# A change to a kernel

A Trainium2 kernel in Tile. Each change is traced through the code before it is run; then its result is given, and at the end why.

## The inputs

From the reference program:

~~~python
kernel_name = 'mk_cond_seq_d1_seqx_r2_8b4419'
_drawn_inputs = setup_inputs
def setup_inputs(seed: int=0):
    np.random.seed(seed)
    _w = jnp.asarray
    def _rec_inputs():
        import jax
        import jax.numpy as jnp
        _rk = jax.random.key(seed)
        x = -0.0003929 + 0.9999 * jax.random.normal(jax.random.fold_in(_rk, 1), (4, 1024, 512), jnp.float32)
        _lenS = 1024 - jax.random.randint(jax.random.fold_in(_rk, 7), (4,), 0, max(1, 1024 // 4) + 1, jnp.int32)
        _lenS2 = 1024 - jax.random.randint(jax.random.fold_in(_rk, 8), (4,), 0, max(1, 1024 // 4) + 1, jnp.int32)
        cond_256 = -0.0209273 + 1.04763 * jax.random.normal(jax.random.fold_in(_rk, 11), (4, 128), jnp.float32)
        return (x, cond_256)
    x, cond_256 = _rec_inputs()
    def _L0_cond_setup():
        import jax, jax.numpy as jnp
        import numpy as np
        EPS = 1e-06
        def act_quant(x):
            scale = 127.0 / jnp.clip(jnp.max(jnp.abs(x), axis=-1, keepdims=True), 1e-05, None)
            return jnp.clip(jnp.round(x * scale), -128.0, 127.0) / scale
        def weight_quant(w):
            scale = 1.0 / jnp.clip(jnp.mean(jnp.abs(w)), 1e-05, None)
            return jnp.clip(jnp.round(w * scale), -1.0, 1.0) / scale
        key = jax.random.key(seed)
        k0, k1, k2, k3, k4 = jax.random.split(key, 5)
        B, S, D, FF, C = (4, 2048, 512, 2048, 128)
        return {'x': jax.random.normal(k0, (B, S, D), jnp.float32), 'cond': jax.random.normal(k1, (B, C), jnp.float32), 'norm_w': jax.random.normal(k2, (D, C), jnp.float32) * 0.02, 'up_w': jax.random.normal(k3, (2 * FF, D), jnp.float32) * 0.02, 'down_w': jax.random.normal(k4, (D, FF), jnp.float32) * 0.02}
    _L0_cond_all = _L0_cond_setup()
    _L0_cond_in = {k: v for k, v in _L0_cond_all.items() if k in ('norm_w', 'up_w', 'down_w')}
    del _L0_cond_all
    return {'x': x, 'cond_256': cond_256, 'L0_cond_norm_w': _L0_cond_in['norm_w'], 'L0_cond_up_w': _L0_cond_in['up_w'], 'L0_cond_down_w': _L0_cond_in['down_w']}
def setup_inputs(seed=0):
    import zlib
    import numpy as np
    out = dict(_drawn_inputs(seed))
    spreads = {}
    factors = {}
    for name, (base, spread) in spreads.items():
        noise = np.random.default_rng([zlib.crc32(name.encode()), seed]).standard_normal(out[name].shape)
        drawn = base * np.exp(spread * noise) if base else spread * noise
        out[name] = jnp.asarray(drawn.astype(out[name].dtype))
    for name, factor in factors.items():
        out[name] = (out[name] * factor).astype(out[name].dtype)
    return out
~~~

## The kernel

This version passes the check below. Parts that the changes do not touch are left out, as marked.

~~~python
from contextlib import ExitStack
from itertools import islice, zip_longest
import concourse.bass as bass
import concourse.tile as tile
from concourse import bass_isa, mybir
from concourse.masks import make_identity
from concourse._compat import with_exitstack
F32 = mybir.dt.float32
F16 = mybir.dt.float16
BF16 = mybir.dt.bfloat16
F8 = mybir.dt.float8e4
I32 = mybir.dt.int32
# ... lines 13 to 16 left out
P = 128
# ... lines 18 to 20 left out
W_UP = 2.0**12
# ... lines 22 to 39 left out
):
    nc = tc.nc
    PE, ACT, DVE, POOL, SP = nc.tensor, nc.scalar, nc.vector, nc.gpsimd, nc.sync
    B, S, D = x.shape
    C = cond.shape[1]
    FF = down_w.shape[1]
    TOK = 512
    HALF = D // 2
    NA = TOK // P
    NK = D // P
    NJ = FF // P
    xf = x.flatten_outer_dims()
    of = out.flatten_outer_dims()
    xv = xf.rearrange("(b h a r) d -> b a r h d", b=B, h=2, a=NA)
    cpool = ctx.enter_context(tc.tile_pool(name="const", bufs=1))
    sm = ctx.enter_context(tc.tile_pool(name="small", bufs=2))
    wpool = ctx.enter_context(tc.tile_pool(name="work", bufs=2))
    psum = ctx.enter_context(tc.tile_pool(name="psum", bufs=2, space=PSUM))
    ident = cpool.tile([P, P], F32, name="ident")
    neghalf = cpool.tile([P, 4], F32, name="neghalf")
    DVE.memset(neghalf, -0.5)
    undo = cpool.tile([P, 8], F32, name="undo")
    undo_up = undo[:, :2]
    DVE.memset(undo_up, 1.0 / W_UP)
# ... lines 64 to 66 left out
    DVE.memset(w_pow[:, :, 1], 0.5 * 2.0**-100 / W_UP)
    unmagic = cpool.tile([P, 1], F32, name="unmagic")
    DVE.memset(unmagic, -MAGIC)
    one = cpool.tile([P, 2], F32, name="one")
    one, down_x = one[:, 0:1], one[:, 1:2]
    DVE.memset(one, 1.0)
    DVE.memset(down_x, 1.0 / X_UP)
    ones = one.to_broadcast([P, P])
    R = cpool.tile([P, 2, NA * 2048], F32, name="R")
# ... lines 76 to 80 left out
    SXY = cpool.tile([P, 2, 7, 2, HALF], F16, name="SXY")
    s_dram = tc.dram_tile([NJ, P, 7 * 2 * HALF], F16, name="s_dram")
    col, row = H[:, 8, 0, :32], H[:, 8, 0, 32:64]
    DVE.memset(col[:, 0:1], 0.0)
    for n in (1, 2, 4, 8, 16):
        DVE.tensor_scalar(col[:, n : 2 * n], col[:, :n], float(n), None, ALU.add)
    DVE.transpose(row, col)
    DVE.memset(ident, 0.0)
    for n in range(0, P, 32):
        c = slice(n, n + 32)
        DVE.tensor_tensor(ident[c, c], row[c], col[c], ALU.is_equal)
    warm = H[:, 9, 0].bitcast(F16)[:, :TOK]
    DVE.memset(warm, 0.0)
    am_dram = tc.dram_tile([B, 2 * TOK], F32, name="am_dram")
    rows_dram = tc.dram_tile([NK * B, P], F32, name="rows_dram")
    def t_view(b):
        v = R[:, b % 2].bitcast(F16)[:, : NA * C_ALL * 2 * HALF]
        return v.rearrange("p (a c l k t) -> p a c l k t", a=NA, c=C_ALL, l=2, k=2)
    def q_view(b):
        v = R[:, b % 2].bitcast(BF16)
        return v.rearrange("p (a h j t) -> p a h j t", a=NA, h=2, j=NJ)
    def m_view(b, h):
        return R[:, b % 2, M_AT + TOK * h : M_AT + TOK * (h + 1)]
    XP = R[:, 0, 0:4096].bitcast(F16)
    XP = XP.rearrange("p (l k t) -> p l k t", l=2, k=NK)
    S_more = R[:, 0, 4096 : 4096 + 7 * HALF].bitcast(F16).rearrange(
        "p (c w f) -> p c w f", c=7, w=2
    )
    A21 = R[:, 0, 6144 : 6144 + 768].bitcast(F16).rearrange("p (n w f) -> p n w f", n=3, w=2)
    FAST = NJ - 11
    T0 = wd.bitcast(F16).rearrange("p a b c d -> p (a b c d)")
    T0 = T0.rearrange("p (c l k t) -> p c l k t", c=4, l=2, k=2)
    KEPT = 3
    TURNED = range(NJ - KEPT, NJ)
    LATER = [NJ - 2, NJ - 1, NJ - 3, *range(NJ - KEPT)]
    def block(g):
        return g if g < NJ else LATER[g % NJ]
    def s_tile(g):
        if NJ <= g < NJ + KEPT:
            return s_tile(block(g))
        if g >= NJ:
            return SXY[:, (g + 1) % 2]
        return S_more if g % 3 == 2 else SXY[:, g % 3]
    def h_slots(g, n=1):
        s = g % NSLOT
        return H[:, s : s + n]
    def pow2_floor(t):
        ti = t.bitcast(I32)
        m = emask[: t.shape[0], : t.shape[-1]]
        DVE.tensor_tensor(ti, ti, m, ALU.bitwise_and)
    def bank(tag, bufs, shape=None, name=None):
        return psum.tile(shape or [P, TOK], F32, name=name or tag, tag=tag, bufs=bufs)
    def po_bank(name, shape=None):
        return bank("po", 3, shape, name)
    scT5 = cpool.tile([P, NK + 1, B], F32, name="scT")
    scT = scT5[:, :NK]
    DVE.memset(scT5[:, NK], 1e-30)
    dx = cpool.tile([P, B], F32, name="dx")
# ... lines 139 to 165 stand in the diff
            mx, v.rearrange("p k b -> p b k"), AX.X, ALU.max, apply_absolute_value=True
        )
        return mx
    def cond_over(mx, b0, b1, tag):
        pm = bank(tag, {"po": 3}.get(tag, 2), [B, P], f"pm_{b0}")[: b1 - b0]
        PE.transpose(pm, mx, ident)
        return pm
    def cond_range_steps(pm, b0, b1):
        n = b1 - b0
        dg = sm.tile([B, B], F32, name=f"dg_{b0}", tag="dg")[:n, :n]
        yield dg
        d4 = sm.tile([B, 1], F32, name=f"d4_{b0}", tag="d4")[:n]
        DVE.tensor_reduce(d4, pm, AX.X, ALU.max)
        yield
        pow2_floor(d4)
        yield
        DVE.tensor_scalar(dg, ident[:n, :n], d4, 1.0 / X_UP, ALU.mult, ALU.mult)
# ... lines 183 to 194 stand in the diff
        in_turn(steps)
        return dg
    def cond_spread(dg, b0, b1, tag):
        n = b1 - b0
        pd = bank(tag, {"po": 3}.get(tag, 2), [P, B], f"pd_{b0}")[:, :n]
        PE.matmul(pd, ones[:n, :], dg, start=True, stop=True)
# ... lines 201 to 208 stand in the diff
        PE.transpose(pr, scT.rearrange("p k b -> p (k b)"), ident)
        return pr
    def cond_rows_copy(pr):
        rows = sm.tile([NK * B, P], F32, name="rows", bufs=1)
        DVE.tensor_copy(rows, pr)
        return rows
    def cond_load_scale(b):
        sc = wpool.tile([P, D], F32, name=f"sc_{b}", tag="sc", bufs=1)
        SP.dma_start(
            out=sc.rearrange("p (k q) -> p k q", k=NK),
            in_=rows_dram.rearrange("(k b) q -> b k q", b=B)[b].partition_broadcast(P),
        )
        return sc
    def cond_bring(b, sc):
        DVE.tensor_scalar(sc, sc, ux[:, b : b + 1], None, ALU.mult)
    sw = cpool.tile([P, NJ, 2], F32, name="sw")
    sg0 = sm.tile([P, NJ, 2], F32, name="sg_0", tag="sg")
    up_v = up_w.rearrange("(t j p) d -> j p t d", t=2, p=P)
    W_SLOT = {1: 12, 2: 13, 0: 14}
    W_EARLY = {3: 11, 4: 6, 5: 7, 6: 9, 7: 10, 8: 11}
    ROW_SLOT = {2: 16, 3: 8, 4: 15, 5: 16}
    iv = {}
    pw = {}
    W_HERE = {9: 3584, 10: 4608, 11: 5632, 12: 7168}
    def wn(j):
        if j in W_HERE:
            return R[:, 1, W_HERE[j] : W_HERE[j] + 2 * D].rearrange("p (t d) -> p t d", t=2)
        return H[:, W_EARLY.get(j, W_SLOT[j % 3])]
    sf = H[:, 17].rearrange("p t (n f) -> p (t n) f", n=2)
    def w_load(j, ts=(1, 0)):
        if j > 2:
            SP.dma_start(out=wn(j), in_=up_v[j])
            return
        for t in ts:
            SP.dma_start(out=wn(j)[:, t], in_=up_v[j][:, t])
    BY_SUM = 3
    def row_place(j):
        return H[:, ROW_SLOT.get(j, 15 + j % 2)]
    def w_largest(j, t0=0, t1=2):
        t = slice(t0, t1)
        am = sm.tile([P, 2], F32, name=f"wam_{j}_{t0}", tag="wam")[:, t]
        if j >= BY_SUM:
            for n in range(2):
                jk = row_place(j).bitcast(F16)[:, n, :D]
                ACT.activation(
                    jk, wn(j)[:, n], AF.Abs, scale=0.5 / W_UP, accum_out=am[:, n : n + 1]
                )
# ... lines 256 to 261 stand in the diff
            DVE.tensor_tensor(w_pow[:, :, 0].bitcast(I32), am.bitcast(I32), emask, ALU.bitwise_and)
            yield
            DVE.tensor_reduce(sw[:, j], w_pow, AX.X, ALU.max)
        else:
            pow2_floor(am)
            yield
            DVE.scalar_tensor_tensor(sw[:, j, t], am, 2.0**-100, undo_up[:, t], ALU.max, ALU.mult)
        yield
        if j not in iv:
            iv[j] = sm.tile([P, 2], F32, name=f"iv_{j}", tag="iv", bufs=3)
        DVE.reciprocal(iv[j][:, t], sw[:, j, t])
    def in_turn(*steps):
        for _ in zip_longest(*steps):
            pass
    def w_factor(j, am, t0=0, t1=2):
        in_turn(w_factor_steps(j, am, t0, t1))
    def w_range(j, t0=0, t1=2):
        w_factor(j, w_largest(j, t0, t1), t0, t1)
    def w_gain(j):
        if j < 3:
            DVE.tensor_tensor(sg0[:, j, :], sw[:, j, :], dx[:, 0:1].to_broadcast([P, 2]), ALU.mult)
        elif j % 2 == 0 or j == NJ - 1:
            c = slice(j - 1, j + 1)
            ACT.activation(sg0[:, c], sw[:, c], AF.Copy, scale=dx[:, 0:1])
    ROWS = 2
    LATE = 6
    def w_scale(j, ts=(1, 0), eng=None):
        eng = eng or (ACT if j >= ROWS else POOL)
        for t in ts:
            w, r = wn(j)[:, t], iv[j][:, t : t + 1]
            if eng is ACT:
                ACT.activation(w, w, AF.Copy, scale=r)
            else:
                eng.tensor_scalar(w, w, r, 1.0, ALU.mult, ALU.mult)
    def w_turn(j, banks=None, ts=(1, 0)):
        if j not in pw:
            pw[j] = banks or [po_bank(f"pw_{j}_{t}") for t in (1, 0)]
        for t in ts:
            n = 1 - t
            for k in range(NK):
                PE.transpose(
                    pw[j][n][:, k * P : (k + 1) * P], wn(j)[:, t, k * P : (k + 1) * P], ident
                )
# ... lines 305 to 307 left out
    def w_split(j):
        c = slice(int(j >= FAST), 4)
        n = row_place(j).bitcast(F16).rearrange("p t (n w f) -> p (t n) w f", n=2, w=2)
        return n[:, c], wn(j).rearrange("p t (n f) -> p (t n) f", n=2)[:, c]
# ... lines 312 to 317 left out
    def w_rows_turn(j):
        n, _ = w_split(j)
        SP.dma_start_transpose(
# ... lines 321 to 339 left out
    def s_sum(j, n, eng=POOL):
        v = wn(j).rearrange("p t (n f) -> p t n f", n=2)
        a11, a12, a21, a22 = v[:, 1, 0], v[:, 1, 1], v[:, 0, 0], v[:, 0, 1]
        o, m, l, op = (
            (0, a21, a22, ALU.add), (2, a11, a21, ALU.subtract),
# ... lines 345 to 348 left out
    def s_parts(j):
        if j >= FAST:
            if j not in s_rows:
                s_rows[j] = [
                    wpool.tile([P, 2, 2, HALF], F16, name=f"s_rows_{j}_{n}", tag="xr") for n in range(2)
# ... lines 354 to 361 left out
    def s_low(j, n, eng=POOL):
        s, f = s_parts(j)[n]
        eng.tensor_tensor(s[:, :, 1], f, s[:, :, 0], ALU.subtract)
    def s_spill(j, n):
# ... lines 366 to 374 left out
        SP.dma_start(
# ... lines 376 to 378 left out
    def s_turn(j, n):
        SP.dma_start_transpose(
# ... lines 381 to 383 left out
    def s_load(g, c0, c1, turn=False):
        s, d = s_tile(g)[:, c0:c1], s_dram[block(g), :, c0 * 2 * HALF : c1 * 2 * HALF]
        if turn and block(g) not in TURNED:
            SP.dma_start_transpose(s.rearrange("p c w (k f) -> p (c w k) f", k=2), d)
        else:
            SP.dma_start(out=s.rearrange("p c w f -> p (c w f)"), in_=d)
# ... lines 390 to 398 left out
    wsum = cpool.tile([P, 2 * NK], F32, name="wsum")
    HF = FF // 2
    ND = 2 * NK
    D_HERE = 6
    dn = {}
    tn = {}
    def d_part(n):
        if n in (6, 7) and n not in dn:
            return R[:, 1, (n - 6) * HF : (n - 5) * HF]
# ... lines 408 to 410 left out
    def d_load(n):
        c, u, _ = d_at(n)
        SP.dma_start(out=d_part(n), in_=down_w[c * P : (c + 1) * P, u * HF : (u + 1) * HF])
    def d_sum(n):
        jk = wpool.tile([P, HF], BF16, name=f"djk_{n}", tag="gm" if n >= D_HERE else "sc", bufs=1)
        ACT.activation(jk, d_part(n), AF.Abs, accum_out=wsum[:, n : n + 1])
    def d_total():
        DVE.tensor_reduce(wmean, wsum, AX.X, ALU.add)
        POOL.partition_all_reduce(wmean, wmean, P, bass_isa.ReduceOp.add)
    def d_mean():
        DVE.tensor_scalar(wmean, wmean, 1.0 / (D * FF), 1e-5, ALU.mult, ALU.max)
        DVE.reciprocal(wsc, wmean)
    D_WD = {3: 2, 4: 1, 5: 3}
    def d_fetch(n):
# ... lines 425 to 427 left out
        else:
            tag = {0: "xn", 1: "xt", 2: "nx", 6: "xn", 7: "nx"}[n]
            dn[n] = wpool.tile([P, HF], F32, name=f"dn_{n}", tag=tag, bufs=1)
# ... lines 431 to 449 left out
    def rsqrt(ssq, rs, eng=POOL):
        eng.tensor_scalar(ssq, ssq, 1.0 / D, EPS, ALU.mult, ALU.add)
        POOL.tensor_tensor(rs, ssq, neghalf[:, : rs.shape[-1]], ALU.pow)
    class Tokens:
        def __init__(self, b, a, at=None, nx_at=None):
            self.b, self.a = b, a
            if at is None:
                if b == 1 and a % 2:
                    v = wpool.tile([P, 2 * TOK], F32, name=f"xa_{b}_{a}", tag="am", bufs=1)
                    self.xn = v.rearrange("p (h d) -> p h d", h=2)
                else:
                    self.xn = wpool.tile([P, 2, D], F32, name=f"xn_{b}_{a}", tag="xn", bufs=1)
                self.xt = wpool.tile([P, 4, HALF], F32, name=f"xt_{b}_{a}", tag="xt", bufs=1)
# ... lines 463 to 468 left out
        def load(self):
            SP.dma_start(out=self.xn, in_=xv[self.b, self.a])
        def square(self, h):
            b, a = self.b, self.a
            if self.ssq is None:
                self.ssq = sm.tile([P, 2], F32, name=f"ssq_{b}_{a}", tag="ssq")
            jk = self.xt.rearrange("p (h n) d -> p h (n d)", h=2)
            ACT.activation(
                jk[:, h], self.xn[:, h], AF.Square, accum_out=self.ssq[:, h : h + 1]
            )
        def root(self):
            self.rs = sm.tile([P, 2], F32, name=f"rs_{self.b}_{self.a}", tag="rs")
            rsqrt(self.ssq, self.rs)
        def norm(self):
            self.square(0)
            self.square(1)
            self.root()
        def scale(self, sc, h):
            xn, r = self.xn[:, h], self.rs[:, h : h + 1]
            if self.b == 1:
                DVE.scalar_tensor_tensor(xn, xn, r, sc, ALU.mult, ALU.mult)
            else:
                ACT.activation(xn, xn, AF.Copy, scale=r)
                POOL.tensor_tensor(xn, xn, sc, ALU.mult)
        def sum(self, n, eng=POOL):
# ... lines 494 to 496 left out
            o, m, l, op = (
                (3, b22, b12, ALU.subtract), (1, b12, b11, ALU.subtract),
                (2, xt[:, 3], b11, ALU.add), (0, b21, xt[:, 2], ALU.subtract),
            )[n]
            eng.tensor_tensor(xt[:, o], m, l, op)
        def scale_and_sum(self, sc):
            for h in range(2):
                self.scale(sc, h)
# ... lines 505 to 513 left out
        def place(self):
            if self.nx_at is None and self.b == 1 and self.a:
                self.nx = toks[0].nx
            elif self.nx_at is None:
                self.nx = wpool.tile(
                    [P, C_ALL, 2, HALF], F16, name=f"nx_{self.b}_{self.a}", tag="nx", bufs=1
                )
            else:
                v = h_slots(self.nx_at, 2).bitcast(F16).rearrange("p s h t -> p (s h t)")
# ... lines 523 to 533 left out
        def turn(self, part=None):
            c = slice(0, C_ALL) if part is None else (slice(0, 2), slice(2, 3), slice(3, 7))[part]
            SP.dma_start_transpose(
# ... lines 537 to 550 left out
    def product(c, g, ps, start, stop):
        s = s_tile(g)[:, PLACE[c]]
        s = s.rearrange("p w (k f) -> p w k f", k=2)
        o = ps.rearrange("p (a t) -> p a t", t=P)
        for n, (w, l, k) in enumerate(TERMS):
            PE.matmul(
# ... lines 557 to 560 left out
    def plain(j, t, h, ps):
# ... lines 562 to 564 left out
        terms = [(w, 1 - w, k) for k in range(NK) for w in (1, 0)]
        high = [(0, 0, k) for k in range(NK)]
        terms = high + terms if j < 2 else terms + high
        for n, (w, l, k) in enumerate(terms):
            PE.matmul(
                ps, a[k // 2][:, w, k % 2, :], XP[:, l, k, h * TOK : (h + 1) * TOK],
# ... lines 571 to 573 left out
    def t0_whole(m, k0, h, eng=DVE):
        v = XP[:, :, k0 : k0 + 2, h * TOK : (h + 1) * TOK]
        eng.tensor_tensor(TMP[m], v[:, 0], v[:, 1], ALU.add)
# ... lines 577 to 583 left out
    def gains(b):
        sg[b] = sm.tile([P, NJ, 2], F32, name=f"sg_{b}", tag="sg")
        DVE.tensor_scalar(sg[b], sw, dx[:, b : b + 1], None, ALU.mult)
    def gain(g, t):
        return sg[g // NJ][:, block(g), t : t + 1]
    def h_half(g, h):
        if g >= NJ and g % NJ in (2, 3):
            g ^= 1
        return h_slots(g)[:, 0, h]
    def nothing():
        pass
    WHOLE = 4
    halves = {}
    def half_gate(j, h):
        tag = ("po", 3) if j == WHOLE else ("A", 2) if h or j == 1 else ("B", 1)
        halves[j, h] = [bank(*tag, name=f"pg_{j}_{h}")]
        plain(j, 1, h, halves[j, h][0])
    def half_gelu(j, h):
        t1 = wpool.tile([P, TOK], F32, name=f"g_{j}_{h}", tag="t1")
        ACT.activation(t1, halves[j, h][0], AF.Gelu, scale=gain(j, 1))
        halves[j, h].append(t1)
    def half_value(j, h):
        tag = ("po", 3) if j == WHOLE and not h else ("E", 2)
        halves[j, h].append(bank(*tag, name=f"pv_{j}_{h}"))
        plain(j, 0, h, halves[j, h][-1])
    def half_out(j, h):
# ... lines 610 to 619 stand in the diff
            if n in between:
                between[n]()
            a = [gate[:, 0], gate[:, 1]] if t else [a21, a22]
            a = a[k // 2].rearrange("p w (k f) -> p w k f", k=2)
            PE.matmul(
                ps[t], a[:, w, k % 2, :], XP[:, l, k, :TOK],
                start=w + l + k == 0, stop=l == 1 and k == NK - 1,
            )
        t1 = wpool.tile([P, TOK], F32, name="g_0_0", tag="t1")
        ACT.activation(t1, ps[1], AF.Gelu, scale=gain(0, 1))
        DVE.scalar_tensor_tensor(h_half(0, 0), ps[0], gain(0, 0), t1, ALU.mult, ALU.mult)
    live = {}
    class Slot:
        def __init__(self, g):
            self.g = g
        def first(self):
            self.A = bank("A", 2, name=f"A_{self.g}")
            product(0, self.g, self.A, True, True)
        def first_copy(self):
            self.B = bank("B", 1, name=f"B_{self.g}")
            ACT.copy(self.B, self.A)
        def fourth(self):
            self.E = bank("E", 2, name=f"E_{self.g}")
            product(4, self.g, self.E, True, True)
        def fourth_copy(self):
            self.v = wpool.tile([P, TOK], F32, name=f"v_{self.g}", tag="v")
            ACT.copy(self.v, self.E)
        def fifth(self):
            product(5, self.g, self.A, False, True)
        def fifth_copy(self):
            self.t2 = wpool.tile([P, TOK], F32, name=f"t2_{self.g}", tag="t2")
            ACT.copy(self.t2, self.A)
        def second(self):
            product(1, self.g, self.B, False, True)
        def second_gelu(self):
            self.t1 = wpool.tile([P, TOK], F32, name=f"t1_{self.g}", tag="t1")
            ACT.activation(self.t1, self.B, AF.Gelu, scale=gain(self.g, 1))
        def third(self):
            product(3, self.g, self.A, False, True)
        def third_out(self):
            DVE.scalar_tensor_tensor(
                h_half(self.g, 0), self.A, gain(self.g, 0), self.t1, ALU.mult, ALU.mult
            )
        def gate(self):
            product(2, self.g, self.E, False, True)
        def gate_sum(self):
            DVE.tensor_tensor(self.t2, self.E, self.t2, ALU.add)
        def gate_gelu(self):
            ACT.activation(self.t2, self.t2, AF.Gelu, scale=gain(self.g, 1))
        def value(self):
            product(6, self.g, self.A, False, True)
        def value_sum(self):
            DVE.tensor_tensor(self.v, self.A, self.v, ALU.add)
        def value_out(self):
            DVE.scalar_tensor_tensor(
                h_half(self.g, 1), self.v, gain(self.g, 0), self.t2, ALU.mult, ALU.mult
# ... lines 676 to 678 left out
    ):
# ... lines 680 to 699 left out
        prev.gate_sum()
# ... lines 701 to 709 left out
    def pair_max(b, i, h):
# ... lines 711 to 715 left out
        def largest():
            gm.append(wpool.tile([P, TOK], F32, name=f"gm_{b}_{i}_{h}", tag="gm", bufs=1))
            DVE.tensor_reduce(gm[0], v, AX.X, ALU.max, apply_absolute_value=True)
        return [largest, lambda: DVE.tensor_tensor(m, m, gm[0], ALU.max)]
    ready = sm.tile([P, 1], F32, name="ready", bufs=1)
    DVE.memset(ready, 0.0)
    def get_ready():
        POOL.partition_all_reduce(ready, ready, P, bass_isa.ReduceOp.max)
    def am_tile(b):
        return wpool.tile([P, 2 * TOK], F32, name=f"am_{b}", tag="am", bufs=1)
    def token_max(b, h, am):
        c = slice(h * TOK, (h + 1) * TOK)
        POOL.partition_all_reduce(am[:, c], m_view(b, h), P, bass_isa.ReduceOp.max)
    def token_scale(h, am):
        c = slice(h * TOK, (h + 1) * TOK)
        yield 0.5, lambda: DVE.tensor_scalar(
            am[:, c], am[:, c], 1e-5, 1.0 / 127.0, ALU.max, ALU.mult
        )
        def part(n):
            c = slice(n * P, (n + 1) * P)
            return lambda: DVE.reciprocal(am[:, c], am[:, c])
        for n in range(h * NA, (h + 1) * NA):
            yield 0.9, part(n)
    FOLD = 16
    def token_row(h, am):
        few = sm.tile([P, TOK // FOLD], F32, name=f"few_{h}", tag="few")[:FOLD]
        v = am[0:1, h * TOK : (h + 1) * TOK]
        SP.dma_start(out=few, in_=v.rearrange("o (p n) -> o p n", p=FOLD))
        return few
    def token_fold(h, few):
        row = wpool.tile([P, TOK], F32, name=f"row_{h}", tag="gm", bufs=1)[0:1]
        DVE.tensor_scalar(few, few, 1e-5, 1.0 / 127.0, ALU.max, ALU.mult)
        DVE.reciprocal(few, few)
        SP.dma_start(out=row.rearrange("o (p n) -> o p n", p=FOLD), in_=few)
        return row
    def token_spread(b, h, row, am):
        c = slice(h * TOK, (h + 1) * TOK)
        POOL.partition_broadcast(am[:, c], row, P)
        SP.dma_start(out=am_dram[b : b + 1, c], in_=row)
    def token_turn(b, am, h0=0, h1=2):
        c = slice(h0 * TOK, h1 * TOK)
        SP.dma_start(out=am_dram[b : b + 1, c], in_=am[0:1, c])
    def token_undo(b, dq, h0=0, h1=2):
        n = slice(h0 * NA, h1 * NA)
        v = am_dram[b : b + 1, h0 * TOK : h1 * TOK].rearrange("o (n p) -> p (o n)", p=P)
        SP.dma_start(out=dq[:, n], in_=v)
        def bring():
            DVE.reciprocal(dq[:, n], dq[:, n])
            DVE.tensor_scalar(dq[:, n], dq[:, n], wmean, None, ALU.mult)
# ... lines 765 to 771 left out
    def quant_scale(b, i, h, s):
        v, _ = grid_of(b, i, h)
        r = s[:, h * TOK : (h + 1) * TOK].rearrange("p (o t) -> p o t", o=1)
        DVE.tensor_tensor(v, v, r.to_broadcast([P, 2, TOK]), ALU.mult)
    def quant_round(b, i, h):
        v, q = grid_of(b, i, h)
        DVE.tensor_scalar(q, by_tile(v), MAGIC, MAGIC, ALU.add, ALU.subtract)
    def quant_up(b, i, h):
        v, _ = grid_of(b, i, h)
        ACT.activation(v, v, AF.Copy, bias=MAGIC)
    def quant_down(b, i, h):
        v, q = grid_of(b, i, h)
        ACT.activation(q, by_tile(v), AF.Copy, bias=-MAGIC)
# ... lines 785 to 787 left out
    def down_load(b, h, a):
        xr = wpool.tile([P, D], F32, name=f"xr_{b}_{h}_{a}", tag="xr")
        SP.dma_start(out=xr, in_=xf[rows_of(b, h, a), :])
        return xr
    def down_mm(b, h, a, po, js, y0=0, y1=2):
        q = q_view(b)
        n = NJ // 2
        for m in js:
            j = block(b * NJ + m)
            PE.matmul(
# ... lines 798 to 802 left out
    def down_end(b, h, a, po, xr, dq, c=slice(None), eng=SP):
        n = h * NA + a
        DVE.scalar_tensor_tensor(xr, po, dq[:, n : n + 1], xr, ALU.mult, ALU.add)
        eng.dma_start(out=of[rows_of(b, h, a), c], in_=xr)
    class Pair:
# ... lines 808 to 810 left out
        def part(self, h, u, dt=BF16):
            v = R[:, self.b % 2].bitcast(dt)
            v = v.rearrange("p (a h u n) -> p a h u n", a=NA, h=2, u=2)
            return v[:, self.a, h, u]
        def sum1(self, place):
            self.s[1] = place.bitcast(BF16)
            DVE.tensor_tensor(self.s[1], self.part(1, 0), self.part(1, 1), ALU.add)
        def sums(self, place2=None, place4=None):
            a11, a12, a21 = self.part(0, 0), self.part(0, 1), self.part(1, 0)
            self.s[2] = place2.bitcast(F16) if place2 is not None else self.part(0, 0, F16)
            self.s[4] = place4.bitcast(F16) if place4 is not None else self.part(0, 1, F16)
# ... lines 822 to 825 left out
        def product(self, w, name, bank, half, start, stop):
# ... lines 827 to 829 left out
            for j in range(n):
                m, po = t[:, :, j], bank[:, half * HALF : (half + 1) * HALF]
                po = po.rearrange("p (c o) -> p c o", c=2)
                PE.matmul(
# ... lines 834 to 836 left out
        def first(self, banks):
# ... lines 838 to 840 left out
            m1 = k3[:, HALF:].rearrange("p (y o) -> p y o", y=1).to_broadcast([P, 2, HALF])
# ... lines 842 to 851 left out
        def third_onto(self):
            for h in range(2):
                self.onto(h, self.banks[2][:, :HALF], slice(HALF, D))
# ... lines 855 to 862 left out
        def fifth(self):
# ... lines 864 to 866 left out
            for h in range(2):
                SP.dma_start(out=of[rows_of(self.b, h, self.a), :], in_=self.xrs[h])
        def onto(self, h, v, c):
            n = h * NA + self.a
            xr = self.xrs[h][:, c]
            DVE.scalar_tensor_tensor(xr, v, self.dq[:, n : n + 1], xr, ALU.mult, ALU.add)
    ctx.enter_context(tc.manual_schedule())
    start_t = sm.tile([P, 1], F32, name="start_t", bufs=1)
    eps = sm.tile([P, 1], F32, name="eps", bufs=1)
    DVE.memset(eps, EPS)
    ACT.dma_start(out=cn, in_=cond)
    X0 = H[:, 4:8].rearrange("p s h d -> p (s h) d")
    def first_load(n, m=1):
        SP.dma_start(
# ... lines 881 to 883 left out
    ssq0 = sm.tile([P, 8], F32, name="ssq0", bufs=1)
    rs0 = sm.tile([P, 8], F32, name="rs0", bufs=1)
    def first_sum(n, eng=ACT):
        v, j, a = X0[:, n], junk[:, n % 4], ssq0[:, n : n + 1]
        if eng is ACT:
            ACT.activation(j, v, AF.Square, accum_out=a)
        else:
            eng.scalar_tensor_tensor(j, v, 1.0, v, ALU.mult, ALU.mult, accum_out=a)
    def rsqrt_root(n, m):
        z = sm.tile([P, m], F32, name=f"newton_{n}", bufs=1)
        ACT.activation(z, ssq0[:, n : n + m], AF.Sqrt, scale=1.0 / D, bias=eps)
        return z
    def rsqrt_steps(n, m, z):
        t, y = ssq0[:, n : n + m], rs0[:, n : n + m]
        ms = sm.tile([P, m], F32, name=f"mean_sq_{n}", bufs=1)
        DVE.reciprocal(y, z)
        yield
        DVE.tensor_scalar(ms, t, 1.0 / D, EPS, ALU.mult, ALU.add)
        yield
        DVE.tensor_tensor(z, y, y, ALU.mult)
        yield
        DVE.scalar_tensor_tensor(z, z, -0.5, ms, ALU.mult, ALU.mult)
        yield
        DVE.scalar_tensor_tensor(y, z, 1.5, y, ALU.add, ALU.mult)
    def first_scale(n, eng):
        r = rs0[:, n : n + 1]
        if eng is ACT:
            ACT.activation(X0[:, n], X0[:, n], AF.Copy, scale=r)
        else:
            eng.tensor_scalar(X0[:, n], X0[:, n], r, 1.0, ALU.mult, ALU.mult)
    def first_turn(n, pts):
        for k in range(NK):
            c = (n % NA) * P
            PE.transpose(pts[k][:, c : c + P], X0[:, n, k * P : (k + 1) * P], ident)
    def first_high(h, k, pt):
        c = slice(h * TOK, (h + 1) * TOK)
        ACT.activation(XP[:, 0, k, c], pt, AF.Copy, scale=scT[:, k, 0:1])
    def first_low(h, k, pt, eng=DVE):
        c = slice(h * TOK, (h + 1) * TOK)
        eng.scalar_tensor_tensor(
            XP[:, 1, k, c], pt, scT[:, k, 0:1], XP[:, 0, k, c], ALU.mult, ALU.subtract
        )
    def keep_warm(n, pz=None):
# ... lines 927 to 990 stand in the diff
    first_high(0, 2, ptx[2])
    first_high(0, 3, ptx[3])
    factor = w_factor_steps(1, am)
    in_turn(islice(factor, 1))
    w_gain(0)
    in_turn(factor)
    w_scale(1)
# ... lines 998 to 1003 stand in the diff
        for k in range(1, NK):
            first_low(0, k, ptx[k])
        first_sum(4)
        first_sum(5)
# ... lines 1008 to 1013 stand in the diff
        ((2, "x"), d_round, 0), ((2, "x"), d_sign, 0), ((2, "y"), d_round, 1),
        ((3, "x"), d_sign, 1), ((3, "x"), d_round, 2), ((3, "y"), d_sign, 2), ((3, "y"), d_round, 3),
        ((4, "x"), d_sign, 3), ((4, "x"), d_round, 4), ((5, "x"), d_sign, 4), ((5, "x"), d_round, 5),
        ((6, "x"), d_sign, 5), ((6, "x"), d_round, 6), ((6, "y"), d_sign, 6), ((6, "y"), d_round, 7),
        ((7, "x"), d_sign, 7),
    ]
    D_MOVES = {
        0: ((lambda j: s_spill(j, 0), 15),), 1: ((lambda j: s_spill(j, 0), 13),),
        3: ((d_turn, 0), (d_fetch, 6), (d_fetch, 7)), 4: ((d_turn, 1),), 6: ((d_turn, 2),), 7: ((d_turn, 3),),
    }
    def second_slot():
        w_turn(1)
        w_high(1)
        first_scale(4, ACT)
        first_scale(5, DVE)
        w_low(1)
    toks, ams, made = {}, {}, {}
    def next_turn(n):
        if ("x", 0) not in made:
            for k in range(NK):
                made["x", k] = po_bank(f"ptx_1_{k}") if k < 3 else bank("A", 2, name="ptx_1_3")
        first_turn(n, [made["x", k] for k in range(NK)])
    def token_load(a):
        toks[a] = Tokens(1, a)
        toks[a].load()
# ... lines 1039 to 1042 left out
    def range_of(j):
        ams[j] = w_largest(j)
# ... lines 1045 to 1050 left out
    T0_SUMS = [
        lambda: t0_sum(3, 3, 1, ALU.subtract), lambda: t0_sum(1, 1, 0, ALU.subtract),
        lambda: t0_sum(0, 3, 0, ALU.add), lambda: t0_sum(2, 2, 0, ALU.subtract),
# ... lines 1054 to 1057 left out
    BOTH = (POOL, DVE)
    STEPS = {
        "turn": next_turn,
        "x_scale": lambda n: first_scale(n, ACT if n % 2 == 0 else DVE),
        "x_high": lambda k: first_high(1, k, made["x", k]),
        "x_low": lambda k: first_low(1, k, made["x", k]),
        "w_load": w_load, "w_range": range_of, "w_factor": lambda j: w_factor(j, ams[j]),
        "w_gain": w_gain, "w_scale": lambda j, t: w_scale(j, (t,)),
# ... lines 1066 to 1070 left out
        "c_largest": keep("mx", lambda: cond_largest(1, B)),
        "c_over": keep("pm", lambda: cond_over(made["mx"], 1, B, "po")),
        "c_range": keep("dg", lambda: cond_range(made["pm"], 1, B)),
        "c_spread": keep("pd", lambda: cond_spread(made["dg"], 1, B, "po")),
        "c_undo": lambda: cond_undo(made["pd"], 1, B),
        "c_rows": keep("pr", cond_rows),
        "c_copy": keep("rows", lambda: cond_rows_copy(made["pr"])),
        "c_store": lambda: SP.dma_start(out=rows_dram, in_=made["rows"]),
# ... lines 1079 to 1081 left out
        "t_root": lambda a: toks[a].root(), "t_scale": lambda a, h: toks[a].scale(made["sc"], h),
        "t_sum": lambda a, n, e=0: toks[a].sum(n, BOTH[e]), "t_high": lambda a, n: toks[a].high(n),
        "t_low": lambda a, n: toks[a].low(DVE, n), "t_turn": lambda a, n: toks[a].turn(n),
        "max": lm, "o_whole": lambda m, k, h: t0_whole(m, k, h, POOL),
# ... lines 1086 to 1091 left out
    SLOT_STEPS = (
        "first", "first_copy", "fourth", "fourth_copy", "fifth", "fifth_copy", "second",
        "second_gelu", "third", "third_out", "gate", "gate_sum", "gate_gelu", "value", "value_sum",
        "value_out",
    )
    def take(steps):
        for step in steps.split():
            name, *at = step.split(".")
            STEPS[name](*map(int, at))
    FIRST_BATCH = """
# ... lines 1102 to 1104 left out
        w_load.3 w_scale.2.0 x_low.1 o_whole.0.0.0 x_low.3 gate.0.1 w_load.10 d_load.6 w_range.3 out.1.0
        w_load.9 w_scale.2.1 s_sum.1.2.1 rows_high.2 s_sum.1.3.1 s_high.1.1 w_factor.3 w_scale.3.0 s_high.1.0
        gate.1.1 c_rows gelu.0.1 rows_low.2 w_load.4 w_range.4 s_spill.0.0 o_WHOLE.3.2.1 w_load.5 w_scale.3.1
        rows_high.3 s_low.1.0.1 rows_turn.2 s_sum.2.0.1 s_sum.2.2 s_low.1.1.1 t_square.0.0 w_factor.4 s_sum.2.1
        s_spill.1.0 w_scale.4.0 o_WHOLE.1.0.1 value.0.1 w_load.13 value.1.1 c_copy c_store rows_low.3 out.0.1
        gelu.1.1 w_scale.4.1 gate.2.0 w_gain.2 value.2.0 rows_turn.3 t_square.0.1 rows_high.4 s_spill.2.1 c_load
        o_sum.0 s_sum.2.3 c_largest o_sum.1 rows_low.4 w_range.5 s_spill.3.1 gate.2.1 s_high.2.1 s_high.2.0
        s_low.2.0.1 o_high.1 gelu.2.0 s_spill.2.0 s_sum.3.0.1 w_factor.5 s_sum.3.1.1 out.1.1 out.2.0 s_sum.3.2
        w_load.14 s_low.2.1 s_high.3.0 s_sum.3.3 o_low.1 w_scale.5.0 w_load.6 s_low.3.0.1 s_sum.4.0.1
        w_scale.5.1 s_high.3.1 rows_turn.4 gate.3.0 rows_high.5 rows_low.5 value.2.1 c_over gate.3.1 value.3.0
        c_range c_spread gelu.2.1 o_high.3 o_low.3 s_low.3.1.1 s_spill.3.0 gate.4.0 gate.4.1 w_gain.4 gelu.3.0
        d_sum.6 s_sum.4.2 s_sum.4.3.1 s_sum.4.1 s_high.4.1 s_high.4.0 w_range.6 max.0.0.0 rows_turn.5 s_low.4.1
        o_sum.2 w_load.7 o_sum.3 s_low.4.0.1 w_factor.6 w_scale.6.1 s_sum.5.0.1 s_sum.5.2.1 s_sum.5.3
        s_spill.4.2 s_spill.5.1 s_high.5.0 s_low.5.0 out.2.1 max.0.1.0 slot.5.0 s_spill.4.1 s_turn.5.0 gelu.3.1
        value.3.1 slot.5.2 w_scale.6.0 rows_high.6 out.3.0 s_sum.6.0.1 o_high.2 s_sum.5.1 s_high.5.1 d_sum.7
# ... lines 1120 to 1122 left out
        w_factor.7 s_low.6.0 w_factor.8 max.1.0.1 s_turn.6.0 s_low.6.1 slot.5.4 slot.5.5 s_spill.6.0 w_scale.7.0
        s_spill.6.1 out.4.0 s_sum.7.0.1 value.4.1 w_scale.7.1 s_sum.7.1 slot.5.13 w_gain.6 rows_high.7
        s_sum.7.2.1 slot.6.0 s_high.7.0 s_low.7.0 rows_low.7 s_spill.4.0 w_scale.8.1 w_scale.8.0 rows_high.8
# ... lines 1126 to 1130 left out
        w_scale.9.1 w_scale.9.0 rows_high.9 t_low.0.2 rows_turn.8 slot.6.8 s_high.8.1 slot.6.9 s_low.8.0
        s_spill.7.1 s_spill.8.0 t_low.0.1 t_turn.0.2 t_high.0.0 slot.7.3 slot.7.4 s_turn.8.0 w_range.10
        s_sum.9.0 slot.8.0 slot.7.6 slot.5.15 w_factor.10 slot.7.10 t_low.0.0 slot.7.5 t_square.1.1 slot.6.10
        s_low.8.1 rows_low.9 slot.7.7 slot.7.13 s_sum.9.2.1 s_spill.8.2 w_scale.10.1 t_square.1.0 slot.8.1
        slot.8.6 s_sum.9.1 s_high.9.0 s_turn.8.1 w_scale.10.0 slot.6.11 slot.7.11 slot.7.12 rows_high.10
        s_sum.9.3 rows_turn.9 s_high.9.1 slot.7.14 slot.7.8 slot.8.7 slot.7.9 slot.8.2 slot.6.12 s_low.9.0
        s_sum.10.0.1 slot.6.15 w_range.11 s_turn.9.0 slot.7.15 w_factor.11 rows_low.10 slot.9.0 w_scale.11.0
        t_root.1 s_sum.10.2.1 slot.9.1 slot.8.3 s_spill.9.0 s_low.9.1 s_sum.10.3.1 s_high.10.0 slot.8.4 slot.9.2
        slot.9.3 s_turn.9.1 slot.9.4 slot.9.5 w_gain.10 slot.9.10 s_sum.10.1.1 t_scale.1.0 s_low.10.0
        w_scale.11.1 t_turn.0.0 rows_turn.10 max.3.0.0 w_range.12 s_spill.9.2 t_scale.1.1 t_sum.1.0 slot.9.13
        slot.9.14 t_sum.1.2 s_high.10.1 t_turn.0.1 rows_high.11 s_low.10.1.1 s_sum.11.1 w_factor.12 t_load.2
        slot.9.6 w_gain.12 t_high.1.1 slot.9.7 slot.8.5 w_scale.12.0 slot.8.10 slot.9.11 slot.9.8 s_spill.10.0
        slot.9.12 rows_low.11 slot.9.9 max.3.0.1 slot.8.13 s_sum.11.0 s_sum.11.2 s_high.11.0 s_low.11.0.1
        t_low.1.1 s_sum.11.3 s_high.11.1 slot.8.14 slot.10.0 slot.10.1 s_turn.10.0 w_scale.12.1 t_high.1.0
# ... lines 1145 to 1150 left out
        s_turn.11.1 slot.11.5 slot.11.2 slot.10.11 w_scale.13.1 rows_turn.12 slot.12.0 w_range.14 w_scale.13.0
        slot.11.3 t_scale.2.0 s_spill.11.1 slot.11.7 s_sum.13.0 s_turn.12.0 s_sum.13.2 rows_high.13 slot.11.13
        slot.11.10 t_scale.2.1 t_sum.2.1 t_sum.2.0.1 w_factor.14 w_load.15 w_gain.14 s_spill.10.1 s_sum.13.3
        s_spill.12.2 w_scale.14.0 slot.11.14 slot.12.1 slot.10.12 rows_low.13 slot.11.11 slot.11.12 slot.10.15
        slot.12.2 slot.12.4 s_turn.12.1 t_turn.1.1 t_turn.1.0 s_sum.13.1.1 slot.12.6 t_sum.2.2 rows_turn.13
        s_high.13.0 slot.12.5 slot.11.8 t_sum.2.3.1 w_scale.14.1 slot.11.15 slot.12.7 slot.12.13 rows_high.14
        s_spill.12.0 slot.11.9 slot.12.3 s_low.13.0 s_turn.13.0 s_sum.14.0.1 slot.13.0 w_range.15 w_factor.15
        gains s_high.13.1 w_scale.15.0 s_low.13.1 slot.12.14 slot.12.10 max.4.0.0 s_sum.14.1.1 slot.13.1
        s_sum.14.2 s_high.14.0 s_sum.14.3 slot.13.2 slot.13.3 max.4.0.1 s_low.14.0.1 t_turn.1.2 t_high.2.2
        slot.13.4 slot.13.5 rows_low.14 slot.12.8 s_turn.13.1 w_scale.15.1 s_high.14.1 t_load.3 t_low.2.2
# ... lines 1161 to 1188 left out
    class Filler:
        def __init__(self):
            self.items = []
        def add(self, slot, cost, f, due=None):
# ... lines 1193 to 1208 left out
    def after(now, n=1):
# ... lines 1210 to 1213 left out
    def add_pair(dve, act, b, i, h, at, then=None):
        steps = pair_max(b, i, h)
# ... lines 1216 to 1250 left out
    for b in range(1, B):
# ... lines 1252 to 1254 left out
        am = am_tile(b - 1)
# ... lines 1256 to 1274 left out
        steps = {}
# ... lines 1276 to 1378 left out
    am = am_tile(b)
# ... lines 1380 to 1405 left out
    for at in ((0, 0), (1, 0), (0, 1), (1, 1), (0, 2)):
# ... lines 1407 to 1412 left out
    def first_half():
        half_max(0)
        few = token_row(0, am)
# ... lines 1416 to 1424 left out
    def half_steps(h):
        for i in range(NJ // 2):
            yield lambda i=i: quant_scale(b, i, h, am)
            if i in ((1, 4, 7) if h else (2, 7)):
                yield lambda i=i: quant_round(b, i, h)
# ... lines 1430 to 1443 left out
    for at in ((1, 2), (0, 3)):
# ... lines 1445 to 1454 left out
    few = token_row(1, am)
# ... lines 1456 to 1520 left out
~~~

## The check

Each version is built for the chip and then run in the instruction-level simulator with its race detector on. The run must end, and the outputs must be finite and agree with the reference within bounds. A version can fail by a data race, a semaphore race, a deadlock, NaN or inf, wrong values, a read of memory that it has not written, or a refusal by the build. The simulator fills memory that was never written with NaN and refuses most reads of bytes that still belong to an earlier tile. Tile gives a tile its slot at its first write; tiles of one tag take their slots in the order in which the code first writes them, while other ready work may be reordered; a deadlock over slots is found when the kernel is built. The race detector takes semaphore waits and drains, with what follows from them, as order. Queue order serves between TensorE's matmuls and transposes, except in the row-tile case below; on another engine it does not order a compute instruction's write after an earlier compute instruction's read, whatever the distance. It also counts as data races, when nothing orders them, two engines on one PSUM bank and 32-partition quadrant, reads included; two matmuls from different row tiles of one tiling mode into one bank and quadrant; and two Pool instructions in which different Q7 cores both read or both write the same 16 partitions, the cores being counted from each operand's start partition. A wait on an engine's compute instruction covers its earlier compute instructions. Most reads of SBUF or PSUM bytes last written under another tensor's name are refused, padding included.

## Change 1, to the kernel above

~~~diff
--- before.py
+++ after.py
@@ -139,27 +139,37 @@
     ux = cpool.tile([P, B], F32, name="ux")
     nw = R[:, 1, 0:512].rearrange("p (k c) -> p k c", k=NK)
     nwT = R[:, 1, 512:1024]
+    dots = R[:, 1, 1024 : 1024 + C]
     cT = R[:, 1, 1024 + C : 1024 + C + B]
     junk = R[:, 1, 2048:4096].rearrange("p (n d) -> p n d", d=D)
     cn = H[0:B, 3, 0, :C]
-    def cond_turn():
-        pt = bank("E", 2, name="pc_t")
+    def cond_turn(pt):
         PE.transpose(pt[:, :B], cn, ident[:B, :B])
         ACT.copy(cT, pt[:, :B])
-    def weight_turn():
-        pt = bank("E", 2, name="nw_t")
+    def weight_turn(pt):
         for k in range(NK):
             PE.transpose(pt[:, k * P : (k + 1) * P], nw[:, k], ident)
         ACT.copy(nwT, pt)
-    def cond_scale(ps):
-        for k in range(NK):
+    def cond_scale_rest(ps, ks):
+        n = B - 1
+        for k in ks:
             PE.matmul(
-                ps[:, k * B : (k + 1) * B], nwT[:, k * P : (k + 1) * P], cT,
+                ps[:, k * n : (k + 1) * n], nwT[:, k * P : (k + 1) * P], cT[:, 1:B],
                 start=True, stop=True,
             )
-    def cond_add(ps):
-        DVE.tensor_scalar(scT, ps.rearrange("p (k b) -> p k b", b=B), 1.0, None, ALU.add)
+    def cond_first_row():
+        pc = bank("B", 1, name="pc")
+        PE.matmul(pc[:, :C], ones[:1, :], cn[:1], start=True, stop=True)
+        return pc
+    def cond_scale(b, rows):
+        for k in range(NK):
+            DVE.scalar_tensor_tensor(
+                dots, nw[:, k], 1.0, rows[:, :C], ALU.mult, ALU.mult, accum_out=scT[:, k, b : b + 1]
+            )
     def cond_largest(b0, b1):
+        if b0 == 0:
+            v = scT[:, :, b0:b1]
+            DVE.tensor_scalar(v, v, 1.0, None, ALU.add)
         v = scT5[:, :, b0:b1]
         mx = sm.tile([P, B], F32, name=f"mx_{b0}", tag="mx")[:, : b1 - b0]
         DVE.tensor_reduce(
@@ -183,12 +193,14 @@
     def cond_range_one(pm):
         d1 = sm.tile([B, 1], F32, name="d4_0", tag="d4")[:1]
         DVE.tensor_reduce(d1, pm, AX.X, ALU.max)
+        yield d1
         pow2_floor(d1)
-        return d1
-    def cond_spread_one(d1):
-        pd = bank("A", 2, [P, B], "pd_0")[:, :1]
-        PE.matmul(pd, down_x[:1].to_broadcast([1, P]), d1, start=True, stop=True)
-        return pd
+    def cond_undo_steps(pd):
+        DVE.reciprocal(ux[:, 0:1], pd)
+        yield
+        DVE.tensor_scalar(scT[:, :, 0], scT[:, :, 0], ux[:, 0:1], None, ALU.mult)
+        yield
+        DVE.tensor_copy(dx[:, 0:1], pd)
     def cond_range(pm, b0, b1):
         steps = cond_range_steps(pm, b0, b1)
         dg = next(steps)
@@ -201,8 +213,6 @@
         return pd
     def cond_undo(pd, b0, b1):
         DVE.reciprocal(ux[:, b0:b1], pd)
-        if b0 == 0:
-            DVE.tensor_scalar(scT[:, :, 0], scT[:, :, 0], ux[:, 0:1], None, ALU.mult)
         DVE.tensor_copy(dx[:, b0:b1], pd)
     def cond_rows():
         pr = po_bank("pr", [NK * B, P])
@@ -256,6 +266,18 @@
             return am
         DVE.tensor_reduce(am, wn(j)[:, t], AX.X, ALU.max, apply_absolute_value=True)
         return am
+    def gate_sum():
+        am = sm.tile([P, 2], F32, name="wam_0_1", tag="wam")[:, 1:2]
+        jk = junk[:, 0].bitcast(F16)[:, :D]
+        ACT.activation(jk, wn(0)[:, 1], AF.Abs, scale=0.5 / W_UP, accum_out=am)
+        return am
+    def gate_factor_steps(am):
+        pow2_floor(am)
+        yield
+        DVE.tensor_scalar(sw[:, 0, 1:2], am, 0.5 * 2.0**-100 / W_UP, None, ALU.max)
+        yield
+        iv[0] = sm.tile([P, 2], F32, name="iv_0", tag="iv", bufs=3)
+        DVE.reciprocal(iv[0][:, 1:2], sw[:, 0, 1:2])
     def w_factor_steps(j, am, t0=0, t1=2):
         t = slice(t0, t1)
         if j >= BY_SUM:
@@ -610,10 +632,9 @@
         _, t1, pv = halves.pop((j, h))
         DVE.scalar_tensor_tensor(h_half(j, h), pv, gain(j, 0), t1, ALU.mult, ALU.mult)
     def plain_first(between):
-        ps = {1: bank("E", 2, name="pg_0_0"), 0: bank("A", 2, name="pv_0_0")}
+        ps = {1: bank("A", 2, name="pg_0_0"), 0: bank("E", 2, name="pv_0_0")}
         gate, a21, a22 = a_parts(0)
-        order = [(1, w, 0, k) for w in range(2) for k in range(2)]
-        order += [(1, w, 0, k) for k in range(2, NK) for w in range(2)]
+        order = [(1, w, 0, k) for k in range(NK) for w in range(2)]
         order += [(0, w, 0, k) for w in range(2) for k in range(NK)]
         order += [(t, 0, 1, k) for k in range(NK) for t in (1, 0)]
         for n, (t, w, l, k) in enumerate(order):
@@ -927,64 +948,69 @@
         pz = pz or bank("A", 2, name="pz")
         for i in range(n):
             PE.matmul(pz, warm[:, :P], warm, start=True, stop=True)
-    def cond_undo_steps(pd):
-        DVE.reciprocal(ux[:, 0:1], pd)
-        yield
-        DVE.tensor_scalar(scT[:, :, 0], scT[:, :, 0], ux[:, 0:1], None, ALU.mult)
-        yield
-        DVE.tensor_copy(dx[:, 0:1], pd)
     first_load(0, 2)
     SP.dma_start(out=nw, in_=norm_w.rearrange("(k p) c -> p k c", p=P))
-    ACT.activation(start_t, one, AF.Gelu)
+    ACT.activation(start_t, one, AF.Sqrt)
+    SP.dma_start(out=R[:, 0, 0:320], in_=x.flatten_outer_dims()[0:128, 0:320])
     first_load(2, 2)
     w_load(0)
     w_load(1)
     first_load(4, 2)
     first_load(6, 2)
     w_load(2)
-    keep_warm(5)
+    pz = bank("A", 2, name="pz")
+    keep_warm(3, pz)
+    pc = cond_first_row()
+    keep_warm(2, pz)
+    nw_t = bank("E", 2, name="nw_t")
+    few = bank("E", 2, name="cond_few")
+    pm, pd, ps = few[:1, P : 2 * P], few[:, 2 * P : 2 * P + 1], few[:, 3 * P : 3 * P + NK * (B - 1)]
+    cond_turn(few)
+    keep_warm(1, pz)
     first_sum(0)
     first_sum(1, DVE)
-    rsqrt(ssq0[:, 0:2], rs0[:, 0:2], DVE)
-    cond_turn()
-    keep_warm(1)
-    weight_turn()
-    pz = bank("A", 2, name="pz")
+    root = rsqrt_root(0, 2)
+    in_turn(rsqrt_steps(0, 2, root))
+    weight_turn(nw_t)
+    cond_scale(0, pc)
+    mx = cond_largest(0, 1)
+    first_scale(0, ACT)
     keep_warm(2, pz)
-    ps = bank("E", 2, name="ps")[:, : NK * B]
-    cond_scale(ps)
-    first_sum(2)
-    first_sum(3, DVE)
-    rsqrt(ssq0[:, 2:4], rs0[:, 2:4], DVE)
-    first_scale(0, ACT)
-    first_scale(1, ACT)
-    am = w_largest(0, 1, 2)
-    factor = w_factor_steps(0, am, 1, 2)
-    in_turn(islice(factor, 1))
-    cond_add(ps)
-    in_turn(islice(factor, 1))
-    mx = cond_largest(0, 1)
-    in_turn(factor)
-    w_scale(0, (1,), POOL)
+    cond_scale_rest(ps, (0,))
     keep_warm(1, pz)
     ptx = [po_bank(f"ptx_0_{k}") for k in range(3)] + [bank("A", 2, name="ptx_0_3")]
     first_turn(0, ptx)
-    pm = cond_over(mx, 0, 1, "E")
+    PE.transpose(pm, mx, ident)
+    first_sum(2)
+    first_sum(3, DVE)
+    root = rsqrt_root(2, 2)
+    am = gate_sum()
+    factor = gate_factor_steps(am)
+    newton = rsqrt_steps(2, 2, root)
+    steps = cond_range_one(pm)
+    dg = next(steps)
+    in_turn(steps)
+    keep_warm(2, pz)
+    PE.matmul(pd, down_x[:1].to_broadcast([1, P]), dg, start=True, stop=True)
+    keep_warm(2, pz)
+    first_scale(1, ACT)
+    in_turn(islice(newton, 2))
+    in_turn(cond_undo_steps(pd), newton)
+    in_turn(factor)
+    w_scale(0, (1,), POOL)
+    first_scale(3, DVE)
+    first_scale(2, ACT)
     first_turn(1, ptx)
+    first_turn(3, ptx)
+    first_turn(2, ptx)
+    w_turn(0, [bank("E", 2, name="pw_0_1"), bank("B", 1, name="pw_0_0")], (1,))
+    cond_scale_rest(ps, (1, 2, 3))
     am = w_largest(0, 0, 1)
-    dg = cond_range_one(pm)
-    first_scale(2, ACT)
-    first_scale(3, ACT)
-    w_turn(0, [bank("E", 2, name="pw_0_1"), bank("B", 1, name="pw_0_0")], (1,))
-    pd = cond_spread_one(dg)
+    factor = w_factor_steps(0, am, 0, 1)
+    first_high(0, 0, ptx[0])
     w_high(0, (1,))
-    first_turn(2, ptx)
-    first_turn(3, ptx)
-    factor = w_factor_steps(0, am, 0, 1)
-    in_turn(islice(factor, 1))
-    in_turn(cond_undo_steps(pd), factor)
+    in_turn(factor)
     w_low(0, (1,))
-    first_high(0, 0, ptx[0])
     w_scale(0, (0,))
     first_high(0, 1, ptx[1])
     am = w_largest(1)
@@ -998,6 +1024,9 @@
     first_low(0, 0, ptx[0])
     def second_part():
         w_turn(0, ts=(0,))
+        ACT.activation(
+            scT[:, :, 1:], ps.rearrange("p (k b) -> p k b", b=B - 1), AF.Copy, bias=1.0
+        )
         w_high(0, (0,))
         w_low(0, (0,))
         w_gain(1)
@@ -1008,6 +1037,7 @@
         first_sum(6)
         first_sum(7)
         rsqrt(ssq0[:, 4:8], rs0[:, 4:8], DVE)
+        ACT.activation(start_t, neghalf[:, 0:1], AF.Gelu)
     D_LATE = [
         ((0, "y"), d_sum, 0), ((0, "y"), d_sum, 1), ((1, "x"), d_sum, 4), ((1, "x"), d_sum, 3),
         ((1, "y"), d_sum, 2), ((1, "y"), d_sum, 5),
~~~

### Trace

1. The diff, in order.
 - `dots = R[:, 1, 1024:1152]` is added. `cond_turn` and `weight_turn` take a bank.
 - `cond_scale_rest` makes three columns per k. `cond_first_row` uses bank B. `cond_scale` becomes DVE dots into `scT[:, k, b]`. `cond_largest` adds 1 for b0 == 0.
 - `cond_range_one` becomes a generator, `cond_undo_steps` moves, and `cond_undo` loses its b0 == 0 arm.
 - `gate_sum` and `gate_factor_steps` give the gate factor of block 0 (tags wam, iv; `junk[:, 0]`).
 - `plain_first` swaps tags A and E and reorders the gate terms.
 - The prologue gets a Sqrt table warm-up, a DMA into `R[:, 0, 0:320]`, one `pz`, shared bank `few`, and Newton rsqrt for tiles 0 to 3.
 - `second_part` writes `scT[:, :, 1:]` on ACT and ends with a Gelu on `start_t`.

2. First row. `PE.matmul(pc[:, :C], ones[:1, :], cn[:1])` has K=1, M=128, N=128, giving `cond[0, c]` on every partition, in 512 bytes of bank B. `cn` is filled by `ACT.dma_start(out=cn, in_=cond)` before it, and `one` by its memset. `cond_scale` multiplies `nw[:, k]` (SBUF) by `rows[:, :C]` (PSUM): one PSUM input, legal for DVE. The sum over c goes to `scT[:, k, 0]`, for k = 0, 1 and 3 alike. It equals the dot that the old matmul gave. `dots` is 1024..1151 and `cT` starts at 1152, so they are disjoint.

3. Is 1.0 added exactly once to each column? Column 0 gets it in `cond_largest(0, 1)`, called once. The later call has b0 = 1 and skips the arm. Columns 1..3 get `bias=1.0` in `second_part`. `ps` is 12 columns; k=0 fills 0..2, k=1 fills 3..5, k=3 fills 9..11, and `"p (k b) -> p k b", b=B - 1` reads [128, 4, 3], matching `scT[:, :, 1:]`. Each column is covered.

4. Is `scT[:, :, 1:]` written before its readers? The readers are `c_rows`, `c_largest` and those after them, in the batch. `second_part` also fills XP low for k = 1..3, which `plain_first`'s low terms need. Its exact call is in omitted lines; the batch's `w_scale.2.0`, `gate.0.1` and then `c_rows` follow the first block's work. `first_high(0, ...)` and the column 0 users read only column 0.

5. Bank `few`: columns 0..3 hold the transposed cond, 128..255 `pm`, 256 `pd`, 384..395 `ps`. Everything fits in 512 fp32. Each product is a single `start=True, stop=True`. A later start clears bits across the bank but not data, as the Trainium skill's PSUM page states, and nobody accumulates here. `ps` k=0 therefore survives the `pm` transpose, `pd` and k=1..3. DVE reads of `pm` and `pd` beside PE writes of the same bank are cross-engine pairs within one tensor, so Tile puts waits between them. Operands with K=1, 4 and 128 all start at partition 0: no second row tile of one mode arises.

6. Slots of E (2). First writes: `few` (`cond_turn`), `nw_t` (`weight_turn`), `pw_0_1`, `pv_0_0`. `nw_t` ends with the ACT copy into `nwT`, so `pw_0_1` takes that slot. `few` lives until `second_part`. Could `pv_0_0` hang? `pw_0_1` is `pw[0][0]`, used for t=1 only, and its readers `w_high(0, (1,))` and `w_low(0, (1,))` precede `plain_first`. Its slot comes free without `few`.

7. Slots of A (2) and B (1). A: `pz`, then `ptx_0_3`, then `pg_0_0`. `pz` has its last matmul before `first_turn(1, ptx)`, so `pg_0_0` gets that slot while `ptx_0_3` waits for `first_low(0, 3)`. The next A tile finds `ptx_0_3` gone after `second_part`. B: `pc` ends with `cond_scale(0, pc)`; `pw_0_0` is first written at `w_turn(0, ts=(0,))` inside `second_part`. No cycle forms.

8. `plain_first` order: gate terms are k=0 w=0, k=0 w=1, ... k=3 w=1: still eight entries, so any `between` key from 8 up is at the same n. The first has w+l+k = 0 and starts; value starts at n=8; stops occur at l=1, k=3. Each bank starts once and first.

9. Newton. `z = sqrt(ssq/D + eps)`, `y = 1/z`, `ms = ssq/D + EPS`, `z = y*y`, `z = -0.5*z*ms`, `y = (z + 1.5)*y`: the right iteration. `eps` is memset before. For tiles 2,3, `in_turn(islice(newton, 2))` runs the reciprocal and the mean; the islice stops without pulling a third item. `in_turn(cond_undo_steps(pd), newton)` runs the other three. `first_scale(3, DVE)` and `first_scale(2, ACT)` follow; `first_scale(0)` and `(1)` need only the completed tiles 0,1. All eight scales have writers.

10. `cond_range_one`: `next(steps)` does the reduce and returns d1 as `dg`; `in_turn(steps)` does `pow2_floor`, before the `pd` matmul. `pd` is [128, 1] = d1/X_UP. Then `ux`, scaled `scT` column 0, `dx`: all before `first_high(0, 0, ...)` and `w_gain(0)`.

11. Gate factor. `gate_sum` gives 0.5·sum|w|/W_UP, floored to a power of two, with minimum `0.5 * 2.0**-100 / W_UP`, which equals the `w_pow[:, :, 1]` constant used for j ≥ 3. With w ≈ 0.02, sum ≈ 8.2, sw ≈ 2^-10 and scaled weights reach about 72. The value half still uses the largest, sw ≈ 2^-16, with scaled weights up to 8192. Does the mismatch matter in `s_sum`, which mixes `a11` and `a21`? Algebraically each half has its own `sw` and gain, so the result is unchanged. Rounding: sums of size about 1300 carried in two fp16 parts keep about 2^-22, so gate numbers near 20 see about 64 times more, around 1e-5 relative. That is small before int8 rounding, though it is the numeric cost of the change. No fp16 overflow arises: the combined rows stay well below 65504.

12. `iv[0]` is made in `gate_factor_steps`, and the value factor meets `if j not in iv` and fills column 0. `w_scale(0, (1,), POOL)` follows `in_turn(factor)`. `junk[:, 0]` as fp16 is 512 of 1024 elements, disjoint from `nwT`, and nobody reads it.

13. The DMA into `R[:, 0, 0:320]` is fp32 to fp32, [128, 320], in bounds. It has no reader. It overlaps XP (`XP[:, 0, 0, 0:640]`); `first_high(0, 0, ...)` writes elements 0..511 and `first_high(1, 0, ...)` the rest, both traced later on the same tensor R, so a WAW wait is made. XP is read only after those writes. Step 4's unseen call does not bear on this.

14. `start_t` with Gelu reads `neghalf[:, 0:1]`, memset at the top. The removed arm of `cond_undo` is replaced by `cond_undo_steps` for column 0; the printed call left has b0 = 1.

15. The forecast is a pass. The riskiest new access is the shared `few` bank, held until `second_part` while `pv_0_0` needs an E slot; it closes on `w_low(0, (1,))` releasing `pw_0_1` first. What remains is the looser gate scale of block 0 and the omitted place of `second_part`.

Verdict before the run: it passes the check (chance of passing: 85 in 100).

### Result

The version passed the check.

## Why change 1 passed

A near version deadlocked:

~~~text
DeadlockException: Deadlock detected!
Tile pd_0_198 (needed by I-199, InstMatmult from kernel.py::202) is waiting for a slot of tag 'A' of pool 'psum' (bufs=2); all of that tag's slots are held by ptx_0_3_180, pz_171.
If the tiles on a line above must be live at the same time, raise bufs= for their tag or give some of them another tag.
  line 1550, in kernel: with _tile.TileContext(nc) as tc:
~~~

From that version to this one (the hunks that bear on the fault; 3 others are left out):

~~~diff
--- before.py
+++ after.py
@@ -198,8 +196,4 @@
         yield d1
         pow2_floor(d1)
-    def cond_spread_one(d1):
-        pd = bank("A", 2, [P, B], "pd_0")[:, :1]
-        PE.matmul(pd, down_x[:1].to_broadcast([1, P]), d1, start=True, stop=True)
-        return pd
     def cond_undo_steps(pd):
         DVE.reciprocal(ux[:, 0:1], pd)
@@ -965,25 +959,27 @@
     first_load(6, 2)
     w_load(2)
-    keep_warm(3)
+    pz = bank("A", 2, name="pz")
+    keep_warm(3, pz)
     pc = cond_first_row()
-    keep_warm(2)
-    cond_turn()
-    keep_warm(1)
+    keep_warm(2, pz)
+    nw_t = bank("E", 2, name="nw_t")
+    few = bank("E", 2, name="cond_few")
+    pm, pd, ps = few[:1, P : 2 * P], few[:, 2 * P : 2 * P + 1], few[:, 3 * P : 3 * P + NK * (B - 1)]
+    cond_turn(few)
+    keep_warm(1, pz)
     first_sum(0)
     first_sum(1, DVE)
     root = rsqrt_root(0, 2)
     in_turn(rsqrt_steps(0, 2, root))
-    weight_turn()
+    weight_turn(nw_t)
     cond_scale(0, pc)
     mx = cond_largest(0, 1)
     first_scale(0, ACT)
-    pz = bank("A", 2, name="pz")
     keep_warm(2, pz)
-    ps = bank("E", 2, name="ps")[:, : NK * (B - 1)]
     cond_scale_rest(ps, (0,))
     keep_warm(1, pz)
     ptx = [po_bank(f"ptx_0_{k}") for k in range(3)] + [bank("A", 2, name="ptx_0_3")]
     first_turn(0, ptx)
-    pm = cond_over(mx, 0, 1, "E")
+    PE.transpose(pm, mx, ident)
     first_sum(2)
     first_sum(3, DVE)
@@ -996,5 +992,5 @@
     in_turn(steps)
     keep_warm(2, pz)
-    pd = cond_spread_one(dg)
+    PE.matmul(pd, down_x[:1].to_broadcast([1, P]), dg, start=True, stop=True)
     keep_warm(2, pz)
     first_scale(1, ACT)
~~~

The place most easily broken is the `pd` product, issued while both slots of tag A are in use. The rule comes from the message: a tile needs a free slot of its tag at its first write, and tag A has `bufs=2`.

In the near version `cond_spread_one` took `bank("A", 2, [P, B], "pd_0")`, and I-199 is refused because `ptx_0_3` and `pz` hold both slots. Neither can be released first. After the `pd` product stand `keep_warm(2, pz)`, then `first_turn(1, ptx)`, `first_turn(3, ptx)` and `first_turn(2, ptx)`, and `ptx_0_3` is read later still by `first_high(0, 3, ptx[3])` and `first_low`.

The passing version asks for no slot there: `pd` is `few[:, 2 * P : 2 * P + 1]`, inside a bank of tag E already written by `cond_turn(few)`. The views stay apart: columns 0 to 3, 128 to 255, 256, and 384 to 395. Every product in the bank has start and stop set, so a later start clears only accumulate bits, not data, as the Trainium skill's PSUM page states.

`few` then lives until the ACT read in `second_part`. The other E slot serves `nw_t`, `pw_0_1` and `pv_0_0` in turn; for A, `pg_0_0` follows `pz`.

On a chip. No chip run of this version is shown, and a pass in the simulator leaves that open.

The trace in hindsight. The forecast was right. Steps 5 to 7 decided it: `pd` placed at column 256 of `few`, and tag A reduced to `pz`, `ptx_0_3`, `pg_0_0`. The trace never says that a separate A tile for `pd` would block on `pz`, the fault of the near version; its slot list still excludes it.

Steps 4, 6 and 7 rest partly on the left-out calls of `second_part` and `plain_first`; the pass settles that no slot cycle forms there. Step 11's error of about 1e-5 is an estimate, and the pass shows only that the outputs stay within the bounds.

To carry over. When a small PSUM product is inserted between uses of long-lived banks, count the slots of its tag at its first write and see whether each holder has a later use that must wait behind that write, as one on the same engine does under `tc.manual_schedule()`; a view in a bank already held needs no slot, but can lengthen that bank's life.
